# A change to a kernel

A Trainium2 kernel in raw Bass. Each change is traced through the code before it is run; then its result is given, and at the end why.

## The inputs

From the reference program:

~~~python
kernel_name = 'mk_gnn_ffn_d2_gnn_r8_2d706c'
~~~

The reference program's inputs, by name, type and shape:

~~~text
x: float32 [1536, 512]
src: int32 [49152]
dst: int32 [49152]
L0_gnn_img_feats: float32 [64, 36, 1024]
L0_gnn_Wf: float32 [512, 256]
L0_gnn_bf: float32 [256]
L0_gnn_Wi: float32 [1024, 256]
L0_gnn_bi: float32 [256]
L0_gnn_Wa: float32 [256, 1]
L0_gnn_ba: float32 [1]
L0_gnn_Wn: float32 [512, 512]
L0_gnn_bn: float32 [512]
L0_gnn_Wim: float32 [1024, 512]
L0_gnn_bim: float32 [512]
L0_gnn_Wap: float32 [1024, 512]
L0_gnn_bap: float32 [512]
L0_ffn_router_w: float32 [512, 8]
L0_ffn_w1: float32 [8, 512, 256]
L0_ffn_b1: float32 [8, 256]
L0_ffn_w2: float32 [8, 256, 512]
L0_ffn_b2: float32 [8, 512]
L0_ffn_gamma: float32 [8, 512]
L0_ffn_beta: float32 [8, 512]
L1_gnn_w_self: float32 [512, 512]
L1_gnn_w_neigh: float32 [512, 512]
L1_gnn_bias: float32 [512]
L1_gnn_gamma: float32 [512]
L1_gnn_beta: float32 [512]
~~~

## The kernel

This version passes the check below. Parts that the changes do not touch are left out, as marked.

~~~python
from contextlib import ExitStack
import concourse.bass as bass
from concourse import mybir
ALU = mybir.AluOpType
ACT = mybir.ActivationFunctionType
F32 = mybir.dt.float32
F32R = mybir.dt.float32r
BF16 = mybir.dt.bfloat16
I32 = mybir.dt.int32
U32 = mybir.dt.uint32
U16 = mybir.dt.uint16
I16 = mybir.dt.int16
AX_X = mybir.AxisListType.X
P = 128
RSQRT_MAGIC = 1597463007.0
TOPK = 2
EXACT = 4096
GNN_EPS = 1e-5
EXPERT_EPS = 1e-6
def gnn_moe_kernel(nc, x, src, dst, img, wf, bf, wi, bi, wa, ba, wn, bn, wim, bim, wap, bap,
                   router, w1, b1, w2, b2, ffn_gamma, ffn_beta,
                   w_self, w_neigh, l1_bias, l1_gamma, l1_beta, out, xf_dram, y_dram):
    N, D = x.shape
    NB = N // P
    DC = D // P
    NJ = N // 512
    JB = 512 // P
    EC = src.shape[1]
    KI, R = img.shape[1], img.shape[2]
    PJ = wf.shape[1]
    PC = PJ // P
    NE, F = w1.shape[0], w1.shape[2]
    FC = F // P
    NCH = (N * TOPK + NE * (P - 1)) // P
    SW = 32
    LOGIT_BANKS = (0, 1, 6)
    L1_BANKS = (0, 1, 7, 2, 3, 4, 5, 6)
    GC = 4
    EG = EC // GC
    WIN = 24
    XG = 3
    GB = NB // XG
    OB = 3
    L1_GROUPS = ((0, 3), (3, 6), (6, 9), (9, 11), (11, 12))
    assert 3 * EG == 8 * R and R % 3 == 0 and PC == 2 and NCH <= SW and D == 512 and N % 512 == 0 and NCH == 31
    with ExitStack() as ctx:
        def sb(name, shape, dt=F32):
            return ctx.enter_context(nc.sbuf_tensor(name, shape, dt))
        def sem(name):
            return ctx.enter_context(nc.semaphore(name))
        ps = ctx.enter_context(nc.psum_tensor("ps", [P, 8, 512], F32))
        AX = 0
        AW = AX + NB * D
        AH = AW + NE * DC * F
        AT = AH + NB * D
        AN = AT + NB * D
        def beneath(name, start, size):
            with ExitStack() as place:
                if start:
                    place.enter_context(nc.sbuf_tensor(name + "_before", [P, start], F32))
                return place.enter_context(nc.sbuf_tensor(name, [P, size], F32R))
# ... lines 62 to 65 left out
        def at(start, size):
            return arena[:, start:start + size]
        x_sb = at(AX, NB * D).rearrange("p (b d) -> p b d", b=NB)
        xn = at(AN, NB * D).rearrange("p (b d) -> p b d", b=NB)
        xT = at(AT, NB * D).rearrange("p (c n) -> p c n", c=DC)
        hT = at(AH, NB * D).rearrange("p (c n) -> p c n", c=DC)
        node_proj = at(AX, PC * N).rearrange("p (m n) -> p m n", m=PC)
# ... lines 73 to 76 left out
        wf_sb = at(AW, DC * PJ).rearrange("p (k n) -> p k n", k=DC)
# ... lines 78 to 88 left out
        xn3 = at(AW, NB * D).rearrange("p (b d) -> p b d", b=NB)
# ... lines 90 to 94 left out
        dst_f = work[:, 480:480 + EC]
# ... lines 96 to 103 left out
        OC = 2 * GC
        WW = NB * WIN
        def pair_rows(start, n):
            return at(start, n * OC // 2).bitcast(I16).rearrange("p (n c) -> p n c", c=OC)
# ... lines 108 to 145 left out
        ident = sb("ident", [P, P])
        ones_bf = sb("ones_bf", [P, P], BF16)
        before_bf = sb("before_bf", [P, P], BF16)
        row0 = sb("row0", [P, P])
        lo_16 = sb("lo_16", [P, EC], I16)
        win_16 = sb("win_16", [P, EC], I16)
        base_f = sb("base_f", [P, EG])
        base_i = sb("base_i", [P, EG], I32)
        outside = sb("outside", [P, 2])
        outside_bf = sb("outside_bf", [P, 1], BF16)
        loose = sb("loose", [P, 1], I32)
# ... lines 157 to 164 left out
        bfi = sb("bfi", [P, 2, PC])
        bfi_sum = sb("bfi_sum", [P, PC])
        wa_sb = sb("wa_sb", [P, PC])
        ba_sb = sb("ba_sb", [P, 1])
# ... lines 169 to 171 left out
        img_bias = sb("img_bias", [P, PC, R])
        img_ctx = work[:, 4608:4608 + D]
# ... lines 174 to 222 left out
        img_in = sem("img_in")
        attw_in = sem("attw_in")
# ... lines 225 to 231 left out
        consts_ready = sem("consts_ready")
# ... lines 233 to 238 left out
        edges_f = sem("edges_f")
        base_ps = sem("base_ps")
        outside_ready = sem("outside_ready")
        outside_ps = sem("outside_ps")
        loose_ready = sem("loose_ready")
# ... lines 244 to 249 left out
        scales_ready = sem("scales_ready")
        xn_ready = sem("xn_ready")
        tr_ps = sem("tr_ps")
        tr_sb = sem("tr_sb")
        img_ps = sem("img_ps")
        img_bias_ready = sem("img_bias_ready")
        img_ctx_ready = sem("img_ctx_ready")
        proj_ps = sem("proj_ps")
        proj_sb = sem("proj_sb")
# ... lines 259 to 281 left out
        lo_ready = sem("lo_ready")
# ... lines 283 to 328 left out
        TR_X, TR_H1, TR_ATT = 0, NB, 2 * NB
        TR_XF = TR_ATT + NJ
        TR_GATE = TR_XF + NB
        TR_X3 = TR_GATE + NJ
# ... lines 333 to 335 left out
        @block.sync
        def _(sp):
            sp.dma_start(src_i, src).then_inc(edges_in, 16)
            sp.dma_start(dst_i, dst).then_inc(edges_in, 16)
            for g in range(XG):
                sp.dma_start(x_sb[:, g * GB:(g + 1) * GB, :], xb_dram[:, g * GB:(g + 1) * GB, :]).then_inc(x_in[g], 16)
            sp.dma_start(img_sb[:], img).then_inc(img_in, 16)
            sp.dma_start(bfi[:, 0, :], bf).then_inc(img_in, 16)
            sp.dma_start(bfi[:, 1, :], bi).then_inc(img_in, 16)
            sp.dma_start(wi_sb, wi.rearrange("(k p) n -> p k n", p=P)).then_inc(img_in, 16)
            sp.dma_start(wim_sb, wim.rearrange("(k p) n -> p k n", p=P)).then_inc(img_in, 16)
            sp.dma_start(wf_sb, wf.rearrange("(k p) n -> p k n", p=P)).then_inc(attw_in, 16)
            sp.dma_start(wa_sb[:], wa).then_inc(attw_in, 16)
            sp.dma_start(ba_sb[:], ba.partition_broadcast(P)).then_inc(attw_in, 16)
            sp.dma_start(wn_sb, wn.rearrange("(k p) n -> p k n", p=P)).then_inc(gnnw_in, 16)
            sp.dma_start(wap_sb, wap.rearrange("(k p) n -> p k n", p=P)).then_inc(gnnw_in, 16)
            sp.dma_start(bn_sb[:], bn).then_inc(gnnw_in, 16)
            sp.dma_start(bim_sb[:], bim).then_inc(gnnw_in, 16)
            sp.dma_start(row_bias[:], bap.partition_broadcast(P)).then_inc(gnnw_in, 16)
            sp.dma_start(rw_sb[:], router.rearrange("(k p) n -> p k n", p=P)).then_inc(gnnw_in, 16)
            sp.dma_start(beta_sb[:], ffn_beta).then_inc(gnnw_in, 16)
            sp.wait_ge(agg_ps, DC * NJ)
            for g in range(XG):
                sp.dma_start(x_sb[:, g * GB:(g + 1) * GB, :], xb_dram[:, g * GB:(g + 1) * GB, :]).then_inc(
                    x_again[g], 16)
            sp.wait_ge(out_ps, NB)
            sp.dma_start(w1_sb.rearrange("p (e k f) -> p e k f", e=NE, k=DC),
                         w1.rearrange("e (k p) f -> p e k f", p=P)).then_inc(w1_in, 16)
            w2v = w2_sb.rearrange("p (e k d) -> p e k d", e=NE, k=FC)
            w2d = w2.rearrange("e (k p) d -> p e k d", p=P)
            sp.dma_start(w2v[:, 0:w2_cut], w2d[:, 0:w2_cut]).then_inc(w2_in, 16)
            sp.wait_ge(xn_ready, 2 * NB)
            sp.dma_start(xf_dram.rearrange("(b p) d -> p b d", p=P), xn).then_inc(xf_out, 16)
            sp.wait_ge(router_ps, 1)
            sp.dma_start(w2v[:, w2_cut:NE], w2d[:, w2_cut:NE]).then_inc(w2_in, 16)
            sp.dma_start(b1_row, b1.partition_broadcast(P)).then_inc(ffn_rows_in, 16)
            sp.wait_ge(xf_out, 16)
            sp.dma_start(b2_row, b2.partition_broadcast(P)).then_inc(ffn_rows_in, 16)
            sp.dma_start(gamma_row, ffn_gamma.partition_broadcast(P)).then_inc(ffn_rows_in, 16)
            def store(j, b):
                sp.wait_ge(yg_ready, j + 1)
                sp.dma_start(y_dram[bass.ds(j * P, P), :], yu[:, b, :]).then_inc(y_out[b], 16)
            with sp.Fori(0, NCH - 1, 2) as j:
                store(j, 0)
                store(j + 1, 1)
            store(NCH - 1, 0)
            sp.wait_ge(hid_ps, NCH)
            sp.dma_start(ws_sb, w_self.rearrange("(k p) n -> p k n", p=P)).then_inc(l1w_in, 16)
            sp.dma_start(row_bias[:], l1_bias.partition_broadcast(P)).then_inc(l1w_in, 16)
            sp.wait_ge(xs_ps, NCH)
            sp.wait_ge(xb_ready, NCH)
            sp.dma_start(l1g_row, l1_gamma.partition_broadcast(P)).then_inc(l1w_in, 16)
            sp.dma_start(l1b_row, l1_beta.partition_broadcast(P)).then_inc(l1w_in, 16)
            sp.wait_ge(agg_ps, 2 * DC * NJ)
            sp.dma_start(wg_sb, w_neigh.rearrange("(k p) n -> p k n", p=P)).then_inc(wg_in, 16)
            for b in range(NB):
                sp.wait_ge(fin_ready, b + 1)
                sp.dma_start(out_dram[:, b, :], x_sb[:, b, :]).then_inc(out_done, 16)
            sp.wait_ge(out_done, 16 * NB)
            for i in range(2):
                sp.wait_ge(y_out[i], 16 * ((NCH + 1 - i) // 2))
        @block.gpsimd
        def _(pool):
            pool.memset(ident[:], 0.0).then_inc(pool_order, 1)
            pool.memset(before_bf[:], 0.0).then_inc(pool_order, 1)
            pool.memset(row0[:], 0.0).then_inc(pool_order, 1)
            pool.wait_ge(pool_order, 3)
            pool.memset(row0[0:1, :], 1.0).then_inc(consts_ready, 1)
            pool.affine_select(out=ident[:], in_=ident[:], compare_op=ALU.not_equal, fill=1.0, base=0,
                               pattern=[[-1, P]], channel_multiplier=1).then_inc(consts_ready, 1)
            pool.affine_select(out=before_bf[:], in_=before_bf[:], compare_op=ALU.is_ge, fill=1.0, base=0,
                               pattern=[[-1, P]], channel_multiplier=1).then_inc(consts_ready, 1)
# ... lines 408 to 414 left out
            def sum_third(i):
                pool.wait_ge(scaled_sb, 3 * i + 3)
                pool.tensor_tensor(tanh_t[2][:, 1, :], tanh_t[2][:, 1, :], wa_sb[:, 1:2].to_broadcast([P, N]),
                                   ALU.mult).then_inc(third_scaled, 1)
                pool.wait_ge(third_scaled, i + 1)
                pool.tensor_tensor(tanh_t[2][:, 1, :], tanh_t[2][:, 1, :], tanh_t[2][:, 0, :],
                                   ALU.add).then_inc(third_ready, 1)
            with pool.Fori(0, R // 3) as i:
                sum_third(i)
            def gather(j):
                if j == 0:
                    pool.wait_ge(tok_ready, 2)
                    pool.wait_ge(xf_out, 16)
                    pool.wait_ge(beta_ps, NB)
                if j >= 2:
                    pool.wait_ge(xs_ps, j - 1)
                    pool.wait_ge(xb_ready, j - 1)
                pool.indirect_dma_start(out=xs[:, j % 2, :], out_offset=None, in_=xf_dram,
                                        in_offset=bass.IndirectOffsetOnAxis(tok[:, j:j + 1], 0)
                                        ).then_inc(xs_in[j % 2], 16)
            def scale(j):
                e = pool.value_load(chunk_e[0:1, j:j + 1], min_val=0, max_val=NE - 1)
                pool.wait_ge(yu_ready, j + 1)
                pool.tensor_tensor(yu[:, j % 2, :], yu[:, j % 2, :], gamma_row[:, bass.ds(e * D, D)],
                                   ALU.mult).then_inc(yg_ready, 1)
# ... lines 440 to 463 left out
            for b in range(NB):
                pool.wait_ge(hi_ready, b + 1)
                pool.wait_ge(tr_ps, TR_X3 + b + 1)
                pool.tensor_tensor(rows_lo[1][:, b, :], xn3[:, b, :], rows_hi[:, b, :].bitcast(F32),
                                   ALU.subtract).then_inc(lo_ready, 1)
            pool.wait_ge(l1w_in, 64)
            def add_beta(g0, g1):
                for b in range(g0, g1):
                    pool.wait_ge(gamma_done, b + 1)
                    pool.tensor_tensor(xn[:, b, :], xn[:, b, :], l1b_row, ALU.add).then_inc(beta_done, 1)
            def add_last(n):
                pool.wait_ge(alu_ready, n + 1)
                for b in range(*L1_GROUPS[n]):
                    pool.tensor_tensor(x_sb[:, b, :], x_sb[:, b, :], xn[:, b, :], ALU.add).then_inc(fin_ready, 1)
            for n, (g0, g1) in enumerate(L1_GROUPS):
                add_beta(g0, g1)
                if n > 0:
                    add_last(n - 1)
            add_last(len(L1_GROUPS) - 1)
        @block.tensor
        def _(pe):
            mm = nc.tensor.matmul
            pe.wait_ge(img_in, 80)
            for m in range(PC):
                for k in range(KI):
                    last = mm(ps[:, 0, m * R:(m + 1) * R], wi_sb[:, k, m * P:(m + 1) * P], img_sb[:, k, :],
                              start=(k == 0), stop=(k == KI - 1))
            last.then_inc(img_ps, 1)
            for k in range(KI):
                last = mm(ps[0:R, 1, :], img_sb[:, k, :], wim_sb[:, k, :], start=(k == 0), stop=(k == KI - 1))
            last.then_inc(img_ps, 1)
            def turn(t, pieces):
                if t >= 2:
                    pe.wait_ge(tr_sb, t - 1)
                if TR_H1 + 2 <= t < TR_ATT + 2:
                    pe.wait_ge(lo_ready, t - TR_H1 - 1)
                for to, fr in pieces:
                    last = nc.tensor.transpose(to, fr, ident[0:fr.shape[0], 0:fr.shape[0]])
                last.then_inc(tr_ps, 1)
            def turn_rows(t0, rows, ready, n0):
                for b in range(NB):
                    pe.wait_ge(ready, n0 + b + 1)
                    bank = ps[:, 6 + (t0 + b) % 2, :]
                    turn(t0 + b, [(bank[:, c * P:(c + 1) * P], rows[:, b, c * P:(c + 1) * P]) for c in range(DC)])
            pe.wait_ge(consts_ready, 9)
            turn_rows(TR_X, xn, xn_ready, 0)
            pe.wait_ge(edges_f, 1)
            pe.wait_ge(img_bias_ready, 1)
            mm(ps[:, 0, 0:EG], row0[:], dst_f[:, 0:EC:GC], start=True, stop=True).then_inc(base_ps, 1)
            pe.wait_ge(attw_in, 48)
            pe.wait_ge(tr_sb, TR_X + NB)
            for t in range(PC * NJ):
                m, j = t // NJ, t % NJ
                if t >= 4:
                    pe.wait_ge(proj_sb, t - 3)
                for k in range(DC):
                    last = mm(ps[:, 2 + t % 4, :], wf_sb[:, k, m * P:(m + 1) * P], xT[:, k, j * 512:(j + 1) * 512],
                              start=(k == 0), stop=(k == DC - 1))
                last.then_inc(proj_ps, 1)
            pe.wait_ge(outside_ready, 1)
            pe.wait_ge(img_ctx_ready, 1)
            mm(ps[:, 1, 0:1], ones_bf[:], outside_bf[:], start=True, stop=True).then_inc(outside_ps, 1)
            pe.wait_ge(loose_ready, 1)
            pe.wait_ge(proj_sb, PC * NJ)
            pe.wait_ge(logits_zero, 1)
            def logits_region(i, u):
                if u < 2:
                    pe.wait_ge(sum_ready, 2 * i + (u + 1))
                else:
                    pe.wait_ge(third_ready, i + 1)
                for j in range(NJ):
                    last = mm(ps[0:R, LOGIT_BANKS[j], :], region_col[:, u, :], tanh_t[u][:, 1, j * 512:(j + 1) * 512],
                              start=False, stop=True, skip_group_check=True)
                last.then_inc(att_ps, 1)
            def window_chunk(g, pair, q):
                if q % OC == 0:
                    pe.wait_ge(win_oh, pair + 1)
                if q % GC == 0:
                    pe.wait_ge(win_bank_free, g + 1)
                last = mm(ps[:, 2 + (q // GC) % 4, 0:WW], oh_lo[q // OC][:, :, q % OC],
                          oh_win[q // OC][:, :, q % OC], start=(q % GC == 0), stop=(q % GC == GC - 1))
                if q % GC == GC - 1:
                    last.then_inc(win_ps, 1)
# ... lines 547 to 551 left out
            def count_chunk(k, c, b, start, stop):
                pe.wait_ge(edge_oh, k * EC + c + 1)
                for s in range(2):
                    for j in range(NJ):
                        last = mm(ps[:, 2 + s * NJ + j, :], oh_src[:, b, s * P:(s + 1) * P],
                                  oh_dst[:, b, j * 512:(j + 1) * 512], start=start, stop=stop)
                last.then_inc(edge_oh_used, 1)
            pe.wait_ge(loose_ready, 1)
            n_loose = pe.value_load(loose[0:1, 0:1], min_val=0, max_val=P)
            with pe.If(n_loose > 0):
                pe.wait_ge(win_bank_free, EG + 4)
                pe.wait_ge(logits_sb, NJ)
                for k in range(NB // 2):
# ... lines 565 to 577 left out
            pe.wait_ge(gnnw_in, 112)
            pe.wait_ge(win_bank_free, EG + 4)
            for t in range(DC * NJ):
                j, m = t // DC, t % DC
# ... lines 582 to 599 left out
            def add_rest(layer, j):
                for s in range(NB):
                    n = (layer * NJ + j) * NB + s
                    pe.wait_ge(rest_ready, n + 1)
                    if layer == 0:
                        pe.wait_ge(lo_ready, s + 1)
                    else:
                        pe.wait_ge(lo_ready, NB + s + 1)
                        mm(ps[:, 6 + j % 2, :], ones_r, cf_rest[:, n % 2, :], start=False, stop=False)
                    for m in range(DC):
# ... lines 610 to 613 left out
            def aggregate(layer):
                for j in range(NJ):
                    if layer == 1:
                        if j < 2:
                            pe.wait_ge(tr_sb, TR_X3 + NB)
                        else:
                            pe.wait_ge(deg_read, j - 1)
                    for m in range(DC):
                        t = (layer * NJ + j) * DC + m
                        if t >= 6 and (layer == 0 or j * DC + m >= 6):
                            pe.wait_ge(agg_sb, t - 5)
                    for s in range(NB):
                        n = (layer * NJ + j) * NB + s
                        if s == NB - 1:
                            with pe.If(n_over > 0):
                                add_rest(layer, j)
                        pe.wait_ge(cf_ready, n + 1)
                        if j == 0:
                            pe.wait_ge(lo_ready, layer * NB + s + 1)
                        for m in range(DC):
                            bank = ps[:, (j * DC + m) % 6, :]
                            mm(bank, rows_hi[:, s, m * P:(m + 1) * P], cf[:, n % 3, :], start=(s == 0), stop=False)
                            last = mm(bank, rows_lo[layer][:, s, m * P:(m + 1) * P], cf[:, n % 3, :], start=False,
                                      stop=(layer == 1 and s == NB - 1))
                            if layer == 1 and s == NB - 1:
                                last.then_inc(agg_ps, 1)
                        if layer == 1:
                            last = mm(ps[:, 6 + j % 2, :], ones_r, cf[:, n % 3, :], start=(s == 0),
                                      stop=(s == NB - 1))
                        last.then_inc(cf_used, 1)
                    if layer == 0:
                        for m in range(DC):
                            mm(ps[:, (j * DC + m) % 6, :], img_ctx[0:R, m * P:(m + 1) * P],
                               attT[0:R, j * 512:(j + 1) * 512], start=False, stop=True).then_inc(agg_ps, 1)
            pe.wait_ge(tr_sb, TR_ATT + NJ)
            aggregate(0)
            def turn_group(g):
                for b in range(g * OB, (g + 1) * OB):
                    pe.wait_ge(xn_ready, NB + b + 1)
                    bank = ps[:, 6 + (TR_XF + b) % 2, :]
                    turn(TR_XF + b, [(bank[:, c * P:(c + 1) * P], xn[:, b, c * P:(c + 1) * P]) for c in range(DC)])
            def route_group(g):
                for b in range(g * OB, (g + 1) * OB):
                    pe.wait_ge(tr_sb, TR_XF + b + 1)
                    for k in range(DC):
                        last = mm(ps[:, 4, b * NE:(b + 1) * NE], xT[:, k, b * P:(b + 1) * P], rw_sb[:, k, :],
                                  start=(k == 0), stop=(k == DC - 1))
                return last
# ... lines 662 to 674 left out
            turn_group(NB // OB - 1)
            route_group(NB // OB - 1).then_inc(router_ps, 1)
            pe.wait_ge(sel_ready, 1)
            for s in range(NB):
# ... lines 679 to 689 left out
            for j in range(NJ):
                bank = ps[0:NE, 6 + (TR_GATE + j) % 2, :]
                turn(TR_GATE + j, [(bank[:, i * P:(i + 1) * P], gate_w[:, 0, j * JB + i, :]) for i in range(JB)])
            pe.wait_ge(tr_sb, TR_GATE + NJ)
            for b in range(NB):
                if b >= 2:
                    pe.wait_ge(beta_read, b - 1)
                mm(ps[:, 4 + b % 2, :], gate_T[0:NE, b * P:(b + 1) * P], beta_sb[:], start=True,
                   stop=True).then_inc(beta_ps, 1)
            pe.wait_ge(w1_in, 16)
            pe.wait_ge(w2_in, 32)
            pe.wait_ge(tok_ready, 2)
            pe.wait_ge(beta_read, NB)
            def turn_tokens(j, b, half, free):
                pe.wait_ge(xs_in[b], 16 * (half + 1))
                if free is not None:
                    pe.wait_ge(xs_T, free)
                for c in range(DC):
                    last = nc.tensor.transpose(ps[:, 4 + b, c * P:(c + 1) * P], xs[:, b, c * P:(c + 1) * P], ident[:])
                last.then_inc(xs_ps, 1)
            def expert_of(j):
                return pe.value_load(chunk_e[0:1, bass.ds(j, 1)], min_val=0, max_val=NE - 1)
            def hidden(j, b, free):
                e = expert_of(j)
                pe.wait_ge(xs_T, j + 1)
                if free is not None:
                    pe.wait_ge(hid_sb, free)
                for k in range(DC):
                    last = mm(ps[:, b, 0:F], xsT[:, b, k, :], w1_sb[:, bass.ds(e * (DC * F) + k * F, F)],
                              start=(k == 0), stop=(k == DC - 1))
                last.then_inc(hid_ps, 1)
            def turn_hidden(j, b, free):
                pe.wait_ge(hid_sb, j + 1)
                if free is not None:
                    pe.wait_ge(hidT_sb, free)
                for c in range(FC):
                    last = nc.tensor.transpose(ps[:, 6 + b, c * P:(c + 1) * P], hb[:, b, c * P:(c + 1) * P], ident[:])
                last.then_inc(hidT_ps, 1)
            def expert_out(j, b, free):
                e = expert_of(j)
                pe.wait_ge(hidT_sb, j + 1)
                if free is not None:
                    pe.wait_ge(yt_ready, free)
                for k in range(FC):
                    last = mm(ps[:, 2 + b, :], hbT[:, b, k, :], w2_sb[:, bass.ds(e * (FC * D) + k * D, D)],
                              start=(k == 0), stop=(k == FC - 1))
                last.then_inc(y_ps, 1)
            def expert_step(n, u, half, more=True):
                hidden(n + u, u % 2, n + (u - 1))
                if more:
                    turn_tokens(n + (u + 1), 1 - u % 2, half, n + u)
                expert_out(n + (u - 1), 1 - u % 2, n + (u - 2) if u > 1 else None)
                turn_hidden(n + u, u % 2, n + (u - 1))
# ... lines 743 to 748 left out
            with pe.Fori(0, (NCH - 5) // 2) as i:
                expert_step(2 * i, 3, i + 2)
                expert_step(2 * i, 4, i + 2)
            expert_step(NCH - 5, 3, NCH // 2)
            expert_step(NCH - 5, 4, 0, more=False)
            expert_out(NCH - 1, 0, NCH - 2)
            turn_rows(TR_X3, xn3, xn_ready, 2 * NB)
            pe.wait_ge(yt_ready, NCH)
            pe.wait_ge(ones_r_ready, 1)
            aggregate(1)
            pe.wait_ge(l1w_in, 64)
            def own(b):
                if b >= 8:
                    pe.wait_ge(l1_read, b - 7)
                elif L1_BANKS[b] in (6, 7):
                    pe.wait_ge(deg_read, NJ - L1_BANKS[b] % 2)
                elif b > 1:
                    pe.wait_ge(agg_sb, 2 * DC * NJ - 5 + L1_BANKS[b])
                for k in range(DC):
                    mm(ps[:, L1_BANKS[b % 8], :], xT[:, k, b * P:(b + 1) * P], ws_sb[:, k, :], start=(k == 0),
                       stop=False)
# ... lines 770 to 773 left out
            for b in range(NB):
                pe.wait_ge(mean_ready, DC * (b // JB + 1))
                for k in range(DC):
                    last = mm(ps[:, L1_BANKS[b % 8], :], hT[:, k, b * P:(b + 1) * P], wg_sb[:, k, :],
# ... lines 778 to 782 left out
        def _(act):
            def evac(to, fr):
                return nc.scalar.activation(to, fr, ACT.Copy)
            def apply_norm(to, fr, b):
                return nc.scalar.activation(to[:, b, :], fr[:, b, :], ACT.Identity, bias=shift[:, b:b + 1],
                                            scale=rstd[:, b:b + 1])
            def turned_out(t0, b, to):
                act.wait_ge(tr_ps, t0 + b + 1)
                evac(to, ps[:, 6 + (t0 + b) % 2, :].rearrange("p (c n) -> p c n", c=DC)).then_inc(tr_sb, 1)
            for g in range(XG):
                act.wait_ge(scales_ready, g + 1)
                for b in range(g * GB, (g + 1) * GB):
                    apply_norm(xn, x_sb, b).then_inc(xn_ready, 1)
                if g == 0:
                    act.wait_ge(img_ps, 2)
                    evac(img_ctx[0:R, :], ps[0:R, 1, :]).then_inc(img_ctx_ready, 1)
                for b in range(g * GB, (g + 1) * GB):
                    turned_out(TR_X, b, xT[:, :, b * P:(b + 1) * P])
            for t in range(PC * NJ):
                m, j = t // NJ, t % NJ
                act.wait_ge(proj_ps, t + 1)
                evac(node_proj[:, m, j * 512:(j + 1) * 512], ps[:, 2 + t % 4, :]).then_inc(proj_sb, 1)
            act.wait_ge(img_bias_ready, 1)
            act.wait_ge(proj_sb, PC * NJ)
            def tanh_region(r, u, before):
                def tanh(m):
                    return nc.scalar.activation(tanh_t[u][:, m, :], node_proj[:, m, :], ACT.Tanh,
                                                bias=img_bias[:, m, bass.ds(r, 1)])
                if before is not None:
                    if u < 2:
                        act.wait_ge(sum_ready, 2 * before + (u + 1))
                    else:
                        act.wait_ge(third_ready, before + 1)
                tanh(0).then_inc(tanh_sb, 1)
                act.wait_ge(tanh_sb, r + 1)
                nc.scalar.activation(tanh_t[u][:, 0, :], tanh_t[u][:, 0, :], ACT.Copy, scale=wa_sb[:, 0:1])
                if before is not None:
                    act.wait_ge(att_ps, 3 * before + (u + 1))
                tanh(1).then_inc(scaled_sb, 1)
# ... lines 822 to 827 left out
            for j in range(NJ):
                evac(logits_T[0:R, j * 512:(j + 1) * 512], ps[0:R, LOGIT_BANKS[j], :]).then_inc(logits_sb, 1)
            def h1_tile(t):
                j, m = t // DC, t % DC
                act.wait_ge(h1_ps, t + 1)
                nc.scalar.activation(hT[:, m, j * 512:(j + 1) * 512], ps[:, 2 + t % 4, :], ACT.Identity,
                                     bias=bn_sb[:, m:m + 1]).then_inc(h1_sb, 1)
# ... lines 835 to 843 left out
            for j in range(NJ):
                t = TR_ATT + j
                act.wait_ge(tr_ps, t + 1)
                evac(attT[0:R, j * 512:(j + 1) * 512], ps[0:R, 6 + t % 2, :]).then_inc(tr_sb, 1)
            for t in range(DC * NJ):
                j, m = t // DC, t % DC
# ... lines 850 to 852 left out
            for g in range(NB // OB):
                act.wait_ge(scales_ready, XG + g + 1)
                for b in range(g * OB, (g + 1) * OB):
                    apply_norm(xn, x_sb, b).then_inc(xn_ready, 1)
                for b in range(g * OB, (g + 1) * OB):
                    turned_out(TR_XF, b, xT[:, :, b * P:(b + 1) * P])
# ... lines 859 to 864 left out
            def tokens_out(j, b, free):
                act.wait_ge(xs_ps, j + 1)
                if free is not None:
                    act.wait_ge(hid_ps, free)
                evac(xsT[:, b], ps[:, 4 + b, :].rearrange("p (c n) -> p c n", c=DC)).then_inc(xs_T, 1)
            def hidden_out(j, b, free):
                act.wait_ge(hidT_ps, j + 1)
                if free is not None:
                    act.wait_ge(y_ps, free)
                nc.scalar.activation(hbT[:, b], ps[:, 6 + b, 0:F].rearrange("p (c n) -> p c n", c=FC),
                                     ACT.Relu).then_inc(hidT_sb, 1)
            def root(j, b):
                act.wait_ge(yv_ready, j + 1)
                nc.scalar.activation(e_mv[:, b, 3:4], e_mv[:, b, 2:3], ACT.Sqrt).then_inc(sd_ready, 1)
            def step(n, u, more=True):
                if more:
                    tokens_out(n + (u + 1), 1 - u % 2, n + u)
                hidden_out(n + u, u % 2, n + (u - 1))
                root(n + (u - 1), 1 - u % 2)
# ... lines 884 to 902 left out
            for t in range(DC * NJ):
                j, m = t // DC, t % DC
                act.wait_ge(agg_ps, DC * NJ + t + 1)
                evac(hT[:, m, j * 512:(j + 1) * 512], ps[:, (j * DC + m) % 6, :]).then_inc(agg_sb, 1)
            n0 = XG + 2 * NB // OB
            for n in range(len(L1_GROUPS) + 1):
                if n > 0:
                    g0, g1 = L1_GROUPS[n - 1]
                    act.wait_ge(scales_ready, n0 + 2 * n)
                    for b in range(g0, g1):
                        apply_norm(xn, x_sb, b).then_inc(xn_ready, 1)
                if n < len(L1_GROUPS):
                    g0, g1 = L1_GROUPS[n]
                    act.wait_ge(scales_ready, n0 + 2 * n + 1)
                    for b in range(g0, g1):
                        apply_norm(xn, xn, b).then_inc(hn_ready, 1)
        @block.vector
        def _(dve):
            order = [0]
            v = nc.vector
            def link(ins):
                order[0] += 1
                ins.then_inc(dve_order, 1)
                dve.wait_ge(dve_order, order[0])
            def rsqrt(to, var, tmp):
                link(v.tensor_scalar(tmp.bitcast(I32), var.bitcast(I32), 1, None, ALU.logical_shift_right))
                link(v.tensor_scalar(to.bitcast(I32), tmp.bitcast(I32), -1.0, RSQRT_MAGIC, ALU.mult, ALU.add))
                for _ in range(3):
                    link(v.tensor_tensor(tmp, to, to, ALU.mult))
                    link(v.scalar_tensor_tensor(out=tmp, in0=tmp, scalar=-0.5, in1=var, op0=ALU.mult, op1=ALU.mult))
                    link(v.scalar_tensor_tensor(out=to, in0=tmp, scalar=1.5, in1=to, op0=ALU.add, op1=ALU.mult))
            def row_scales(g0, g1):
                for b in range(g0, g1):
                    last = v.bn_aggr(mv[:, b, :], stats[:, b, :])
                link(last)
                link(v.tensor_scalar(var_e[:, g0:g1], mv[:, g0:g1, 1], GNN_EPS, None, ALU.add))
                rsqrt(rstd[:, g0:g1], var_e[:, g0:g1], nt_a[:, g0:g1])
                v.scalar_tensor_tensor(out=shift[:, g0:g1], in0=mv[:, g0:g1, 0], scalar=-1.0, in1=rstd[:, g0:g1],
                                       op0=ALU.mult, op1=ALU.mult).then_inc(scales_ready, 1)
            def row_norms(g0, g1):
                for b in range(g0, g1):
                    last = v.bn_stats(stats[:, b, :], x_sb[:, b, :])
                link(last)
                row_scales(g0, g1)
            dve.wait_ge(consts_ready, 9)
            v.tensor_copy(iota_f[:], iota_i[:])
            v.tensor_copy(first_key[:], key_i[:])
            v.memset(one_f[:], 1.0)
            v.memset(sel_bf[:], 0.0)
            for b in range(NB):
                v.memset(block_col[:, b:b + 1], float(b))
            link(v.tensor_copy(iota_p[:], iota_pi[:]))
            for g in range(XG):
                dve.wait_ge(x_in[g], 16)
                row_norms(g * GB, (g + 1) * GB)
            dve.wait_ge(img_in, 80)
            link(v.tensor_tensor(bfi_sum[:], bfi[:, 0, :], bfi[:, 1, :], ALU.add))
            dve.wait_ge(img_ps, 2)
            for m in range(PC):
                last = v.tensor_scalar(img_bias[:, m, :], ps[:, 0, m * R:(m + 1) * R], bfi_sum[:, m:m + 1], None,
                                       ALU.add)
            last.then_inc(img_bias_ready, 1)
            dve.wait_ge(edges_in, 32)
            v.tensor_copy(dst_f, dst_i).then_inc(edges_f, 1)
            v.tensor_scalar(edge_t.bitcast(I32), src_i, 7, None, ALU.logical_shift_right)
            link(v.tensor_scalar(edge_u.bitcast(I32), src_i, P - 1, None, ALU.bitwise_and))
            link(v.tensor_copy(lo_16[:], edge_u.bitcast(I32)))
            dve.wait_ge(base_ps, 1)
            link(v.tensor_scalar(base_f[:], ps[:, 0, 0:EG], float(N - WIN), None, ALU.min))
            v.tensor_copy(base_i[:], base_f[:])
            dve.wait_ge(edges_f, 1)
            link(v.tensor_tensor(edge_u.rearrange("p (g c) -> p g c", c=GC), dst_f.rearrange("p (g c) -> p g c", c=GC),
                                 base_f[:].unsqueeze(2).to_broadcast([P, EG, GC]), ALU.subtract))
            v.tensor_reduce(outside[:, 0:1], edge_u, AX_X, ALU.max)
            v.tensor_reduce(outside[:, 1:2], edge_u, AX_X, ALU.min)
            link(v.scalar_tensor_tensor(out=win_16[:], in0=edge_t.bitcast(I32), scalar=float(WIN), in1=edge_u,
                                        op0=ALU.mult, op1=ALU.add))
            link(v.tensor_scalar(outside[:, 0:1], outside[:, 0:1], WIN - 0.5, None, ALU.is_gt))
            link(v.tensor_scalar(outside[:, 1:2], outside[:, 1:2], 0.0, None, ALU.is_lt))
            v.tensor_tensor(outside_bf[:], outside[:, 0:1], outside[:, 1:2], ALU.max).then_inc(outside_ready, 1)
            dve.wait_ge(outside_ps, 1)
            v.tensor_copy(loose[:], ps[:, 1, 0:1]).then_inc(loose_ready, 1)
            def window_rows(pair, k):
                for to, num, of in ((oh_lo[k], num_win[:, 0:P, :], lo_16), (oh_win[k], num_win, win_16)):
                    last = v.tensor_tensor(to, num, of[:, bass.ds(OC * pair, OC)].unsqueeze(1).to_broadcast(
                        [P, num.shape[1], OC]), ALU.is_equal)
                last.then_inc(win_oh, 1)
            def window_add(g, u):
                base = dve.value_load(base_i[0:1, bass.ds(g, 1)], min_val=0, max_val=N - WIN)
                dve.wait_ge(win_ps, g + 1)
                dve.wait_ge(win_bank_free, g + 4)
                at_base = counts[:, :, bass.ds(base, WIN)]
                v.tensor_tensor(at_base, at_base, ps[:, 2 + u % 4, 0:WW].rearrange("p (b w) -> p b w", w=WIN),
                                ALU.add).then_inc(win_bank_free, 1)
            def mark_region(r, u):
                v.tensor_scalar(region_col[:, u, :], iota_f[:, 0:R], iota_f[:, bass.ds(r, 1)], None, ALU.is_equal)
            def sum_region(r, u):
                mark_region(r, u)
                dve.wait_ge(scaled_sb, r + 1)
                if u == 1:
                    mark_region(r + 1, 2)
                v.scalar_tensor_tensor(out=tanh_t[u][:, 1, :], in0=tanh_t[u][:, 1, :], scalar=wa_sb[:, 1:2],
                                       in1=tanh_t[u][:, 0, :], op0=ALU.mult, op1=ALU.add).then_inc(sum_ready, 1)
            dve.wait_ge(counts_zero, 1)
            dve.wait_ge(loose_ready, 1)
            dve.wait_ge(img_ctx_ready, 1)
            dve.wait_ge(proj_sb, PC * NJ)
            v.memset(nt_b[:, 0:1], 0.0).then_inc(win_bank_free, 4)
            for j in range(NJ):
                last = v.memset(ps[0:R, LOGIT_BANKS[j], :], 0.0)
            last.then_inc(logits_zero, 1)
            v.tensor_copy(num_win, iota_n[:, 0:WW].unsqueeze(2).to_broadcast([P, WW, OC])).then_inc(num_ready, 1)
            dve.wait_ge(num_ready, 1)
            window_rows(0, 0)
            sum_region(0, 0)
            sum_region(1, 1)
            window_rows(1, 1)
            def window_turn(i, more=True):
                for u in range(8):
                    if u % 2 == 0 and (more or u < 4):
                        window_rows(4 * i + (u // 2 + 2), (u // 2 + 2) % 4)
                    if u == 4 and more:
                        sum_region(3 * i + 3, 0)
                    if u == 7 and more:
                        sum_region(3 * i + 4, 1)
                    window_add(8 * i + u, u)
            with dve.Fori(0, R // 3 - 1) as i:
                window_turn(i)
            window_turn(R // 3 - 1, more=False)
            dve.wait_ge(win_bank_free, EG + 4)
            def edge_rows(k, c, b):
                v.tensor_scalar(oh_src[:, b, :], iota_n[:, 0:2 * P], src_k[:, bass.ds(c, 1)], None, ALU.is_equal)
                v.tensor_scalar(oh_dst[:, b, :], iota_n, dst_f[:, bass.ds(c, 1)], None,
                                ALU.is_equal).then_inc(edge_oh, 1)
            n_loose = dve.value_load(loose[0:1, 0:1], min_val=0, max_val=P)
            with dve.If(n_loose > 0):
                for k in range(NB // 2):
                    v.tensor_scalar(src_k, src_i, float(-2 * P * k), None, ALU.add).then_inc(src_k_ready, 1)
                    dve.wait_ge(src_k_ready, k + 1)
                    for c in range(2):
                        if k >= 1:
                            dve.wait_ge(edge_oh_used, k * EC + c - 1)
                        edge_rows(k, c, c)
                    with dve.Fori(0, EC // 2 - 1) as c:
                        for i in range(2):
                            dve.wait_ge(edge_oh_used, 2 * c + (k * EC + i + 1))
                            edge_rows(k, 2 * c + (i + 2), i)
                    dve.wait_ge(edge_oh_used, (k + 1) * EC)
                    for s in range(2):
                        last = v.tensor_copy(counts[:, 2 * k + s, :],
# ... lines 1053 to 1055 left out
            v.memset(nt_b[:, 0:1], 0.0).then_inc(counts_ready, 1)
            dve.wait_ge(attw_in, 48)
            dve.wait_ge(logits_turned, 1)
            link(v.tensor_scalar(att, ps[:, 0, 0:NB * R].rearrange("p (b r) -> p b r", b=NB), ba_sb[:, 0:1], None,
# ... lines 1060 to 1079 left out
            def rest_tiles(layer, j):
                for s in range(NB):
                    n = (layer * NJ + j) * NB + s
                    span = counts[:, s, j * 512:(j + 1) * 512]
                    if n >= 2:
                        dve.wait_ge(rest_used, n - 1)
                    v.tensor_copy(cf_rest[:, n % 2, :], span).then_inc(rest_rounded, 1)
                    dve.wait_ge(rest_rounded, n + 1)
                    v.tensor_tensor(cf_rest[:, n % 2, :], span, cf_rest[:, n % 2, :].bitcast(F32),
                                    ALU.subtract).then_inc(rest_ready, 1)
            def count_tiles(layer, j, s0, s1):
                for s in range(s0, s1):
                    n = (layer * NJ + j) * NB + s
                    if s == NB - 1:
                        with dve.If(n_over > 0):
                            rest_tiles(layer, j)
                    if n >= 3:
                        dve.wait_ge(cf_used, n - 2)
                    v.tensor_copy(cf[:, n % 3, :], counts[:, s, j * 512:(j + 1) * 512]).then_inc(cf_ready, 1)
# ... lines 1099 to 1176 left out
            def hidden_bias(j, b, free):
                e = dve.value_load(chunk_e[0:1, bass.ds(j, 1)], min_val=0, max_val=NE - 1)
                dve.wait_ge(hid_ps, j + 1)
                if free is not None:
                    dve.wait_ge(hidT_ps, free)
                v.tensor_tensor(hb[:, b, :], ps[:, b, 0:F], b1_row[:, bass.ds(e * F, F)], ALU.add).then_inc(hid_sb, 1)
            def residual(j, b):
                dve.wait_ge(y_ps, j + 1)
                dve.wait_ge(xb_ready, j + 1)
                v.tensor_tensor(yt[:, b, :], ps[:, 2 + b, :], xb[:, b, :], ALU.add).then_inc(yt_ready, 1)
                dve.wait_ge(yt_ready, j + 1)
                v.bn_stats(e_stats[:, b, :], yt[:, b, :]).then_inc(es_ready, 1)
                dve.wait_ge(es_ready, j + 1)
                v.memset(nt_b[:, 0:1], 0.0)
                v.bn_aggr(e_mv[:, b, 0:2], e_stats[:, b, :]).then_inc(em_ready, 1)
                dve.wait_ge(em_ready, j + 1)
                v.tensor_scalar(e_mv[:, b, 2:3], e_mv[:, b, 1:2], EXPERT_EPS, None, ALU.add).then_inc(yv_ready, 1)
# ... lines 1194 to 1240 left out
            def mean_span(j):
                dve.wait_ge(cf_used, (NJ + j + 1) * NB)
                link(v.tensor_scalar(deg_inv, ps[:, 6 + j % 2, :], 1.0, None, ALU.max))
                v.reciprocal(deg_inv, deg_inv).then_inc(deg_read, 1)
                dve.wait_ge(deg_read, j + 1)
                for m in range(DC):
                    dve.wait_ge(agg_sb, (NJ + j) * DC + m + 1)
                    part = hT[:, m, j * 512:(j + 1) * 512]
                    v.tensor_tensor(part, part, deg_inv, ALU.mult).then_inc(mean_ready, 1)
# ... lines 1250 to 1291 left out
            def alu_of(n):
                dve.wait_ge(xn_ready, 3 * NB + L1_GROUPS[n][1])
                alu_step(*L1_GROUPS[n])
# ... lines 1295 to 1315 left out
_OUTS = [((1536, 512), 'float32')]
def kernel(**inputs):
# ... lines 1318 to 1321 left out
    def cols(a):
        return np.asarray(a).reshape(-1, 128).T
# ... lines 1324 to 1342 left out
    for name, a in laid.items():
        a = np.ascontiguousarray(a)
        arrays[f"in_{name}_dram"] = a
        args.append(nc.dram_tensor(f"in_{name}_dram", a.shape, mb.dt.from_np(a.dtype), kind="ExternalInput").ap())
    for i, (shape, dtype) in enumerate(_OUTS):
        dt = mb.dt.from_np(np.dtype(dtype))
        args.append(nc.dram_tensor(f"out_{i}_dram", shape, dt, kind="ExternalOutput").ap())
    args.append(nc.dram_tensor("tokens_dram", (1536, 512), mb.dt.float32, kind="Internal").ap())
    args.append(nc.dram_tensor("expert_rows_dram", (31 * 128, 512), mb.dt.float32, kind="Internal").ap())
# ... lines 1352 to 1355 left out
~~~

## The check

Each version is built for the chip and then run in the instruction-level simulator with its race detector on. The run must end, and the outputs must be finite and agree with the reference within bounds. A version can fail by a data race, a semaphore race, a deadlock, NaN or inf, wrong values, a read of memory that it has not written, or a refusal by the build. The simulator fills memory that was never written with NaN and refuses most reads of bytes that still belong to an earlier tile.

## Change 1, to the kernel above

~~~diff
--- before.py
+++ after.py
@@ -339,14 +339,14 @@
             sp.dma_start(dst_i, dst).then_inc(edges_in, 16)
             for g in range(XG):
                 sp.dma_start(x_sb[:, g * GB:(g + 1) * GB, :], xb_dram[:, g * GB:(g + 1) * GB, :]).then_inc(x_in[g], 16)
+            sp.dma_start(wf_sb, wf.rearrange("(k p) n -> p k n", p=P)).then_inc(attw_in, 16)
+            sp.dma_start(wa_sb[:], wa).then_inc(attw_in, 16)
+            sp.dma_start(ba_sb[:], ba.partition_broadcast(P)).then_inc(attw_in, 16)
             sp.dma_start(img_sb[:], img).then_inc(img_in, 16)
             sp.dma_start(bfi[:, 0, :], bf).then_inc(img_in, 16)
             sp.dma_start(bfi[:, 1, :], bi).then_inc(img_in, 16)
             sp.dma_start(wi_sb, wi.rearrange("(k p) n -> p k n", p=P)).then_inc(img_in, 16)
             sp.dma_start(wim_sb, wim.rearrange("(k p) n -> p k n", p=P)).then_inc(img_in, 16)
-            sp.dma_start(wf_sb, wf.rearrange("(k p) n -> p k n", p=P)).then_inc(attw_in, 16)
-            sp.dma_start(wa_sb[:], wa).then_inc(attw_in, 16)
-            sp.dma_start(ba_sb[:], ba.partition_broadcast(P)).then_inc(attw_in, 16)
             sp.dma_start(wn_sb, wn.rearrange("(k p) n -> p k n", p=P)).then_inc(gnnw_in, 16)
             sp.dma_start(wap_sb, wap.rearrange("(k p) n -> p k n", p=P)).then_inc(gnnw_in, 16)
             sp.dma_start(bn_sb[:], bn).then_inc(gnnw_in, 16)
@@ -483,6 +483,34 @@
         @block.tensor
         def _(pe):
             mm = nc.tensor.matmul
+            def turn(t, pieces):
+                if t >= 2:
+                    pe.wait_ge(tr_sb, t - 1)
+                if TR_H1 + 2 <= t < TR_ATT + 2:
+                    pe.wait_ge(lo_ready, t - TR_H1 - 1)
+                for to, fr in pieces:
+                    last = nc.tensor.transpose(to, fr, ident[0:fr.shape[0], 0:fr.shape[0]])
+                last.then_inc(tr_ps, 1)
+            def turn_rows(t0, rows, n0, b0, b1):
+                for b in range(b0, b1):
+                    pe.wait_ge(xn_ready, n0 + b + 1)
+                    bank = ps[:, 6 + (t0 + b) % 2, :]
+                    turn(t0 + b, [(bank[:, c * P:(c + 1) * P], rows[:, b, c * P:(c + 1) * P]) for c in range(DC)])
+            pe.wait_ge(consts_ready, 9)
+            for j in range(NJ):
+                turn_rows(TR_X, xn, 0, j * JB, (j + 1) * JB)
+                pe.wait_ge(attw_in, 48)
+                pe.wait_ge(tr_sb, TR_X + (j + 1) * JB)
+                for m in range(PC):
+                    t = j * PC + m
+                    if t >= 4:
+                        pe.wait_ge(proj_sb, t - 3)
+                    for k in range(DC):
+                        last = mm(ps[:, 2 + t % 4, :], wf_sb[:, k, m * P:(m + 1) * P], xT[:, k, j * 512:(j + 1) * 512],
+                                  start=(k == 0), stop=(k == DC - 1))
+                    last.then_inc(proj_ps, 1)
+            pe.wait_ge(edges_f, 1)
+            mm(ps[:, 7, 0:EG], row0[:], dst_f[:, 0:EC:GC], start=True, stop=True).then_inc(base_ps, 1)
             pe.wait_ge(img_in, 80)
             for m in range(PC):
                 for k in range(KI):
@@ -492,37 +520,8 @@
             for k in range(KI):
                 last = mm(ps[0:R, 1, :], img_sb[:, k, :], wim_sb[:, k, :], start=(k == 0), stop=(k == KI - 1))
             last.then_inc(img_ps, 1)
-            def turn(t, pieces):
-                if t >= 2:
-                    pe.wait_ge(tr_sb, t - 1)
-                if TR_H1 + 2 <= t < TR_ATT + 2:
-                    pe.wait_ge(lo_ready, t - TR_H1 - 1)
-                for to, fr in pieces:
-                    last = nc.tensor.transpose(to, fr, ident[0:fr.shape[0], 0:fr.shape[0]])
-                last.then_inc(tr_ps, 1)
-            def turn_rows(t0, rows, ready, n0):
-                for b in range(NB):
-                    pe.wait_ge(ready, n0 + b + 1)
-                    bank = ps[:, 6 + (t0 + b) % 2, :]
-                    turn(t0 + b, [(bank[:, c * P:(c + 1) * P], rows[:, b, c * P:(c + 1) * P]) for c in range(DC)])
-            pe.wait_ge(consts_ready, 9)
-            turn_rows(TR_X, xn, xn_ready, 0)
-            pe.wait_ge(edges_f, 1)
-            pe.wait_ge(img_bias_ready, 1)
-            mm(ps[:, 0, 0:EG], row0[:], dst_f[:, 0:EC:GC], start=True, stop=True).then_inc(base_ps, 1)
-            pe.wait_ge(attw_in, 48)
-            pe.wait_ge(tr_sb, TR_X + NB)
-            for t in range(PC * NJ):
-                m, j = t // NJ, t % NJ
-                if t >= 4:
-                    pe.wait_ge(proj_sb, t - 3)
-                for k in range(DC):
-                    last = mm(ps[:, 2 + t % 4, :], wf_sb[:, k, m * P:(m + 1) * P], xT[:, k, j * 512:(j + 1) * 512],
-                              start=(k == 0), stop=(k == DC - 1))
-                last.then_inc(proj_ps, 1)
             pe.wait_ge(outside_ready, 1)
-            pe.wait_ge(img_ctx_ready, 1)
-            mm(ps[:, 1, 0:1], ones_bf[:], outside_bf[:], start=True, stop=True).then_inc(outside_ps, 1)
+            mm(ps[:, 7, EG:EG + 1], ones_bf[:], outside_bf[:], start=True, stop=True).then_inc(outside_ps, 1)
             pe.wait_ge(loose_ready, 1)
             pe.wait_ge(proj_sb, PC * NJ)
             pe.wait_ge(logits_zero, 1)
@@ -648,10 +647,7 @@
             pe.wait_ge(tr_sb, TR_ATT + NJ)
             aggregate(0)
             def turn_group(g):
-                for b in range(g * OB, (g + 1) * OB):
-                    pe.wait_ge(xn_ready, NB + b + 1)
-                    bank = ps[:, 6 + (TR_XF + b) % 2, :]
-                    turn(TR_XF + b, [(bank[:, c * P:(c + 1) * P], xn[:, b, c * P:(c + 1) * P]) for c in range(DC)])
+                turn_rows(TR_XF, xn, NB, g * OB, (g + 1) * OB)
             def route_group(g):
                 for b in range(g * OB, (g + 1) * OB):
                     pe.wait_ge(tr_sb, TR_XF + b + 1)
@@ -752,7 +748,7 @@
             expert_step(NCH - 5, 3, NCH // 2)
             expert_step(NCH - 5, 4, 0, more=False)
             expert_out(NCH - 1, 0, NCH - 2)
-            turn_rows(TR_X3, xn3, xn_ready, 2 * NB)
+            turn_rows(TR_X3, xn3, 2 * NB, 0, NB)
             pe.wait_ge(yt_ready, NCH)
             pe.wait_ge(ones_r_ready, 1)
             aggregate(1)
@@ -789,19 +785,22 @@
             def turned_out(t0, b, to):
                 act.wait_ge(tr_ps, t0 + b + 1)
                 evac(to, ps[:, 6 + (t0 + b) % 2, :].rearrange("p (c n) -> p c n", c=DC)).then_inc(tr_sb, 1)
-            for g in range(XG):
-                act.wait_ge(scales_ready, g + 1)
-                for b in range(g * GB, (g + 1) * GB):
+            def norm_span(j):
+                act.wait_ge(scales_ready, j + 1)
+                for b in range(j * JB, (j + 1) * JB):
                     apply_norm(xn, x_sb, b).then_inc(xn_ready, 1)
-                if g == 0:
-                    act.wait_ge(img_ps, 2)
-                    evac(img_ctx[0:R, :], ps[0:R, 1, :]).then_inc(img_ctx_ready, 1)
-                for b in range(g * GB, (g + 1) * GB):
+            norm_span(0)
+            for j in range(NJ):
+                for b in range(j * JB, (j + 1) * JB):
                     turned_out(TR_X, b, xT[:, :, b * P:(b + 1) * P])
-            for t in range(PC * NJ):
-                m, j = t // NJ, t % NJ
-                act.wait_ge(proj_ps, t + 1)
-                evac(node_proj[:, m, j * 512:(j + 1) * 512], ps[:, 2 + t % 4, :]).then_inc(proj_sb, 1)
+                if j + 1 < NJ:
+                    norm_span(j + 1)
+                for m in range(PC):
+                    t = j * PC + m
+                    act.wait_ge(proj_ps, t + 1)
+                    evac(node_proj[:, m, j * 512:(j + 1) * 512], ps[:, 2 + t % 4, :]).then_inc(proj_sb, 1)
+            act.wait_ge(img_ps, 2)
+            evac(img_ctx[0:R, :], ps[0:R, 1, :]).then_inc(img_ctx_ready, 1)
             act.wait_ge(img_bias_ready, 1)
             act.wait_ge(proj_sb, PC * NJ)
             def tanh_region(r, u, before):
@@ -955,20 +954,13 @@
             for g in range(XG):
                 dve.wait_ge(x_in[g], 16)
                 row_norms(g * GB, (g + 1) * GB)
-            dve.wait_ge(img_in, 80)
-            link(v.tensor_tensor(bfi_sum[:], bfi[:, 0, :], bfi[:, 1, :], ALU.add))
-            dve.wait_ge(img_ps, 2)
-            for m in range(PC):
-                last = v.tensor_scalar(img_bias[:, m, :], ps[:, 0, m * R:(m + 1) * R], bfi_sum[:, m:m + 1], None,
-                                       ALU.add)
-            last.then_inc(img_bias_ready, 1)
             dve.wait_ge(edges_in, 32)
             v.tensor_copy(dst_f, dst_i).then_inc(edges_f, 1)
             v.tensor_scalar(edge_t.bitcast(I32), src_i, 7, None, ALU.logical_shift_right)
             link(v.tensor_scalar(edge_u.bitcast(I32), src_i, P - 1, None, ALU.bitwise_and))
             link(v.tensor_copy(lo_16[:], edge_u.bitcast(I32)))
             dve.wait_ge(base_ps, 1)
-            link(v.tensor_scalar(base_f[:], ps[:, 0, 0:EG], float(N - WIN), None, ALU.min))
+            link(v.tensor_scalar(base_f[:], ps[:, 7, 0:EG], float(N - WIN), None, ALU.min))
             v.tensor_copy(base_i[:], base_f[:])
             dve.wait_ge(edges_f, 1)
             link(v.tensor_tensor(edge_u.rearrange("p (g c) -> p g c", c=GC), dst_f.rearrange("p (g c) -> p g c", c=GC),
@@ -981,7 +973,14 @@
             link(v.tensor_scalar(outside[:, 1:2], outside[:, 1:2], 0.0, None, ALU.is_lt))
             v.tensor_tensor(outside_bf[:], outside[:, 0:1], outside[:, 1:2], ALU.max).then_inc(outside_ready, 1)
             dve.wait_ge(outside_ps, 1)
-            v.tensor_copy(loose[:], ps[:, 1, 0:1]).then_inc(loose_ready, 1)
+            v.tensor_copy(loose[:], ps[:, 7, EG:EG + 1]).then_inc(loose_ready, 1)
+            dve.wait_ge(img_in, 80)
+            link(v.tensor_tensor(bfi_sum[:], bfi[:, 0, :], bfi[:, 1, :], ALU.add))
+            dve.wait_ge(img_ps, 2)
+            for m in range(PC):
+                last = v.tensor_scalar(img_bias[:, m, :], ps[:, 0, m * R:(m + 1) * R], bfi_sum[:, m:m + 1], None,
+                                       ALU.add)
+            last.then_inc(img_bias_ready, 1)
             def window_rows(pair, k):
                 for to, num, of in ((oh_lo[k], num_win[:, 0:P, :], lo_16), (oh_win[k], num_win, win_16)):
                     last = v.tensor_tensor(to, num, of[:, bass.ds(OC * pair, OC)].unsqueeze(1).to_broadcast(
@@ -1007,6 +1006,7 @@
             dve.wait_ge(loose_ready, 1)
             dve.wait_ge(img_ctx_ready, 1)
             dve.wait_ge(proj_sb, PC * NJ)
+            dve.wait_ge(img_bias_ready, 1)
             v.memset(nt_b[:, 0:1], 0.0).then_inc(win_bank_free, 4)
             for j in range(NJ):
                 last = v.memset(ps[0:R, LOGIT_BANKS[j], :], 0.0)
~~~

### Trace

1. The diff, hunk by hunk.
- SP: the three `attw_in` loads (`wf_sb`, `wa_sb`, `ba_sb`) move ahead of the five `img_in` loads.
- PE: `turn_rows` gets a block range. Transposes and projection interleave per span `j`, with `t = j * PC + m`. The base product moves to `ps[:, 7, 0:EG]`, the image products (banks 0, 1) come after it, and the outside product moves to `ps[:, 7, EG:EG + 1]`. PE waits on `img_bias_ready` and `img_ctx_ready` go.
- PE: `turn_group` and the TR_X3 call use the new `turn_rows`.
- ACT: `norm_span`, turned-out blocks and projection evacuation interleave; the `img_ctx` evacuation goes last.
- DVE: the image bias block moves after `loose`; reads move to bank 7; a wait on `img_bias_ready` precedes the logits memsets.

2. Constants. N = 1536 and D = 512 give NB = 12, DC = 4, NJ = 3, JB = 4, GB = 4, PC = 2. `norm_span(j)` waits `scales_ready` j + 1 and reads blocks 4j to 4j + 3. DVE publishes groups of GB = 4, so each wait covers exactly its blocks.

3. Can the interleaved loop stall? ACT `norm_span(0)` raises `xn_ready` to 4. PE transposes blocks 0 and 1; block 2 needs `tr_sb` 1, which ACT posts after `tr_ps` 1. After `tr_sb` 4 and `attw_in` 48, PE runs t = 0, 1. ACT then runs `norm_span(1)` (`xn_ready` 8) without needing PE, and evacuates t = 0, 1. PE block 4 needs `xn_ready` 5 and `tr_sb` 3, both reached. Span 1 repeats with t = 2, 3. In span 2 blocks 8 to 11 need `xn_ready` 12, posted before ACT waits for `proj_ps` 3. Then t = 4 needs `proj_sb` 1 and t = 5 needs 2, both already posted. No cycle.

4. Does the later chain stall? DVE after the three norms posts `edges_f`, then waits `base_ps`. PE reaches base after its projections, which need ACT and the `attw_in` loads. PE then needs `img_in` 80, from unconditional loads, runs the image products, and waits `outside_ready`. DVE posts that needing only `base_ps`. PE runs the outside product, DVE posts `loose_ready`, then `img_ps` 2 is already there and `img_bias_ready` follows. ACT needs `img_ps` 2, then `img_bias_ready`. DVE then needs `img_ctx_ready` and `proj_sb` 6, and posts `logits_zero` for PE. Every wait named here has an earlier independent producer among the printed lines.

5. Projection banks. t = 0..5 use banks 2, 3, 4, 5, 2, 3. The reuse at t = 4 waits `proj_sb` 1, the evacuation of t = 0; t = 5 waits 2. ACT uses the same `t` and `2 + t % 4`. The window products reuse banks 2 to 5 only after `win_bank_free` gets 4, which DVE issues after `proj_sb` 6.

6. `node_proj` lies on `x_sb`: `[m, j]` starts at AX + 1536m + 512j, which is x block 3m + j. Could an early evacuation destroy a block not yet normalized? Span 0 writes blocks 0 and 3, span 1 blocks 1 and 4, span 2 blocks 2 and 5. Blocks 0 to 3 are read by `norm_span(0)`. Block 4 belongs to group 1, and `proj_ps` 4 follows PE transposes that waited `xn_ready` 8. Block 5 likewise precedes t = 5. DVE statistics for those blocks precede `scales_ready`. DVE may still read blocks 8 to 11, which are untouched. The chain orders write after read.

7. `xT` and `xn`. Span j reads columns 512j to 512j + 511, written by blocks 4j to 4j + 3, and `tr_sb` 4(j + 1) covers them. ACT writes the next span's columns only after its `proj_ps` waits for span j. Tanh starts after `proj_sb` 6, so any tanh tile over `xT` follows PE's reads.

8. Bank 7. Blocks 1, 3, ..., 11 used it for transposes, and PE's span-2 wait `tr_sb` 12 means ACT has read block 11. The base product then writes columns 0 to EG - 1. DVE reads after `base_ps`. The outside product, with start set, clears bits over the bank, not data (as the Trainium skill's page on PSUM states), and is gated by `outside_ready`, which follows the linked base read. DVE reads column EG after `outside_ps`. PE passes `loose_ready` before any later use, so no simultaneous access. EG + 1 must be at most 512: 3 EG = 8R with `R` at most 128 gives EG at most 341, so it fits.

9. Banks 0, 1, 6. The image products are the first users of 0 and 1. DVE reads bank 0 after `img_ps` 2, then memsets it in its own queue, with the new `img_bias_ready` wait between. ACT reads bank 1; the memset waits `img_ctx_ready`. Bank 6's last transpose (block 10) was evacuated before `proj_sb` 6. The dropped PE waits guarded only banks 0 and 1 among printed accesses, and base and outside no longer use them.

10. Removed DVE order: the edge work used to follow `img_ps` 2, and ACT's first `xT` write did too. Could `wi_sb` or `wim_sb` share bytes with `xT`, `dst_f`, or the edge scratch, now written before PE reads those weights? Their definitions are in left-out lines, so this stays unproved. `xn` was already written before `img_ps`, so it was never covered. `wf_sb`, `wn_sb` and `wap_sb` load with no wait beside them, which suits a common weight region at AW, but no printed line decides it. Pool lines 408 to 414 are also left out.

11. `img_ctx` (work 4608 to 5119) is written later now. Formerly it ran unordered beside the edge scratch writes, so those are disjoint, and the window work waits `img_ctx_ready`. `wa_sb` and `wf_sb` readers still sit behind `attw_in` 48 through PE and `proj_ps`.

12. Later callers. `turn_group` passes n0 = NB and blocks 3g to 3g + 2: wait NB + b + 1 and bank 6 + (TR_XF + b) % 2, identical to before. TR_X3 with 2NB over 0 to NB is identical. The `t >= 2` and TR_H1 guards see the same `t`.

13. Forecast. No fault follows from the printed lines. The riskiest printed access is the early `node_proj` write over `x_sb`, closed by `pe.wait_ge(xn_ready, n0 + b + 1)` ahead of each span's projection. The residual risk is an alias of the image weights in unseen lines, which would be a data race. A pass is expected.

Verdict before the run: it passes the check (chance of passing: 80 in 100).

### Result

The version passed the check.

## Why change 1 passed

A near version failed with a data race:

~~~text
RaceCondition: Single-core race (core 0)
WRITE(ps) without proper synchronization with prior op READ(ps) which is DVE instruction #96, but this WRITE is only synchronized with DVE instructions through #95.
Prior Instruction I-5650 : DVE TensorScalarPtr wait:S[img_ps]>=2 out=[dt.float32@img_bias_set:[[72, 128], [1, 36]]] in=[dt.float32@ps_set:[[4096, 128], [1, 36]], dt.float32@bfi_sum_set:[[2, 128], [1, 1]]] op0=AluOpType.add reverse0=False op1=AluOpType.bypass reverse1=False apply_transpose=False is_tensor_scalar_addr=False is_scalar_tensor_tensor=False is_tensor_tensor_scan=False negate_second_output=False 
[cut]
~~~

From that version to this one:

~~~diff
--- before.py
+++ after.py
@@ -1007,4 +1007,5 @@
             dve.wait_ge(img_ctx_ready, 1)
             dve.wait_ge(proj_sb, PC * NJ)
+            dve.wait_ge(img_bias_ready, 1)
             v.memset(nt_b[:, 0:1], 0.0).then_inc(win_bank_free, 4)
             for j in range(NJ):
~~~

The near version broke at PSUM bank 0. DVE reads `ps[:, 0, m * R:(m + 1) * R]` into `img_bias`, then clears the bank with `v.memset(ps[0:R, LOGIT_BANKS[j], :], 0.0)`, where `LOGIT_BANKS[0]` is 0.

Before the change, the bias block came early. Later `link` waits on `dve_order` and the PE wait on `img_bias_ready` ahead of the base product stood between read and memset. The change moves the block to just before the memsets. Of the waits left there, `img_ctx_ready` and `proj_sb` come from ACT work issued ahead of ACT's own `img_bias_ready` wait, so neither carries the bias read. `dve.wait_ge(img_bias_ready, 1)` does: its increment sits on the last bias instruction.

The near version differs by that line alone. Its message names the bias `TensorScalarPtr`, DVE #96, as the read, and says the write is synchronized only through #95, likely the linked `bfi_sum` add. The writer is cut off; likely it is the bank 0 memset.

If the writer is that memset, the message supplies the rule: a DVE write needs a wait or an explicit drain even after a DVE read of the same bytes. The Trainium skill's page on VectorE measures stale data from a missing same-engine wait only for read-after-write, so harm on a chip from the near version is not shown.

The trace in hindsight. The forecast was right. Step 9 decided it: it places the new `img_bias_ready` wait between the bank 0 read and the memset. Step 13 nevertheless named the `node_proj` write as the riskiest printed access; the near run points to bank 0.

Step 10 is false in "`xn` was already written before `img_ps`, so it was never covered": only group 0, blocks 0 to 3, preceded ACT's `act.wait_ge(img_ps, 2)`. Blocks 4 to 11 followed it.

Steps 7 and 10 touched left-out definitions. The pass settles, for the simulator, step 10's doubt about aliases of the image weights. The message's 36-column operand gives R = 36, so EG = 96, well inside step 8's bound.

To carry over. When a block that reads a PSUM bank is moved to just before a same-engine write of that bank, list the waits that used to stand between them and check that one remaining wait covers the read's own completion.
